# A change to a kernel

A Trainium2 kernel in raw Bass. Each change is traced through the code before it is run; then its result is given, and at the end why.

## The inputs

From the reference program:

~~~python
kernel_name = 'mk_gps_d2_gnn_r16_a26f34'
~~~

The reference program's inputs, by name, type and shape:

~~~text
x: float32 [3125, 256]
src: int32 [100000]
dst: int32 [100000]
edge_weight: float32 [100000]
L0_gnn_W_self: float32 [256, 256]
L0_gnn_W_neighbor: float32 [256, 256]
L0_gnn_bias: float32 [256]
L0_mix_W_qkv: float32 [256, 768]
L0_mix_b_qkv: float32 [768]
L0_mix_W_out: float32 [256, 256]
L0_mix_b_out: float32 [256]
L0_ffn_W1: float32 [256, 1024]
L0_ffn_b1: float32 [1024]
L0_ffn_Wg: float32 [1024, 8]
L0_ffn_bg: float32 [8]
L0_ffn_Wd: float32 [8, 1024, 256]
L0_ffn_bd: float32 [8, 256]
L1_gnn_weight: float32 [256, 256]
L1_gnn_bias: float32 [256]
L1_mix_Wq: float32 [256, 256]
L1_mix_bq: float32 [256]
L1_mix_Wk: float32 [256, 256]
L1_mix_bk: float32 [256]
L1_mix_Wv: float32 [256, 256]
L1_mix_bv: float32 [256]
L1_mix_Wo: float32 [256, 256]
L1_mix_bo: float32 [256]
L1_mix_W1: float32 [256, 1024]
L1_mix_b1: float32 [1024]
L1_mix_W2: float32 [1024, 256]
L1_mix_b2: float32 [256]
L1_mix_ln1_g: float32 [256]
L1_mix_ln1_b: float32 [256]
L1_mix_ln2_g: float32 [256]
L1_mix_ln2_b: float32 [256]
L1_ffn_Wg: float32 [256, 8]
L1_ffn_bg: float32 [8]
L1_ffn_W1: float32 [8, 256, 512]
L1_ffn_b1: float32 [8, 512]
L1_ffn_W2: float32 [8, 512, 256]
L1_ffn_b2: float32 [8, 256]
~~~

## The kernel

This version passes the check below. Parts that the changes do not touch are left out, as marked.

~~~python
import math
from contextlib import ExitStack
import concourse.bass as bass
from concourse import mybir
F32 = mybir.dt.float32
BF16 = mybir.dt.bfloat16
I32 = mybir.dt.int32
ALU = mybir.AluOpType
ACT = mybir.ActivationFunctionType
AX = mybir.AxisListType
N, E, D = 3125, 100000, 256
B = 125
NB = N // B
NT = E // B
KC = D // 128
GS, GR = 6, 6
CH = GS * GR
NTP = NT + CH
# ... lines 19 to 27 left out
G = 5
NS = NB // G
HALVES = ((0, 3 * B), (3 * B, G * B))
PT = 2 * B
# ... lines 32 to 38 stand in the diff
    eng.sem_clear(sem)
class Chain:
    def __init__(self, eng, sem):
        self.eng, self.sem, self.n = eng, sem, 0
# ... lines 43 to 46 left out
    def restart(self):
        if self.n:
            self.eng.sem_clear(self.sem)
        self.n = 0
def program(nc, a, out):
    ctx = ExitStack()
    with ctx:
        def sb(name, shape, dt=F32):
            return ctx.enter_context(nc.sbuf_tensor(name, shape, dt))
        def sem(name):
            return ctx.enter_context(nc.semaphore(name))
        def pair(name):
            return [sem(name + "0"), sem(name + "1")]
        banks = [ctx.enter_context(nc.psum_tensor(f"bank{i}", [128, 512], F32)) for i in range(8)]
        ps_agg, ps_kv = banks[0], banks[7]
        ps_t, ps_h, ps_y = banks[1:3], banks[3:5], banks[5:7]
        feat0 = nc.dram_tensor("feat0", (N, D), F32).ap()
# ... lines 64 to 69 stand in the diff
        tile_min = nc.dram_tensor("tile_min", (TR, TC), F32).ap()
# ... lines 71 to 74 left out
        iota = sb("iota", [B, B])
        base = sb("base", [B, NB])
        base_col = sb("base_col", [NB, 1])
        ones = sb("ones", [128, B])
# ... lines 79 to 85 left out
        dst_f = sb("dst_f", [B, NTP])
        w_f = sb("w_f", [B, NTP])
        src_i = sb("src_i", [B, NTP], I32)
        lo_tab = sb("lo_tab", [1, NB], I32)
        n_tab = sb("n_tab", [1, NB], I32)
        cum_tab = sb("cum_tab", [1, NB + 1], I32)
        cum_f = sb("cum_f", [1, NB + 1])
        n_f = sb("n_f", [1, NB])
# ... lines 94 to 97 left out
        oh = sb("oh", [B, CH, B])
        inv_out = sb("inv_out", [B, NB])
# ... lines 100 to 106 left out
        p_cur = sb("p_cur", [B, G])
# ... lines 108 to 125 left out
        wn = sb("wn", [128, KC, D])
        wo = sb("wo", [128, KC, D])
        kvo = sb("kvo", [128, KC, D])
        kvd = sb("kvd", [128, KC, 132])
        wg = sb("wg", [128, J0, E0])
        be = sb("be", [B, 2, D])
# ... lines 132 to 135 left out
        bias0 = bias_f[:, 0:4 * D]
# ... lines 137 to 143 stand in the diff
        row_a = cut(0, 2560).rearrange("p (i n) -> p i n", i=G)
        row_b = cut(2560, 3840).rearrange("p (i n) -> p i n", i=G)
        x1, y, f_out = (cut(n, 1280).rearrange("p (i n) -> p i n", i=G) for n in (6400, 7680, 8960))
# ... lines 147 to 151 left out
        v1 = cut(15300, G * 258).rearrange("p (i c n) -> p i c n", i=G, c=2)
# ... lines 153 to 158 stand in the diff
        bn6 = sb("bn6", [B, G, 6])
        mv = sb("mv", [B, G, 2])
        sd = sb("sd", [B, G])
        rs = sb("rs", [B, G])
# ... lines 163 to 169 left out
        def scratch(rows, at, n):
# ... lines 171 to 181 stand in the diff
        l_x, l_edge, l_w0, l_wh, l_l1, l_c, l_b1 = (
            sem(n) for n in ("x_loaded", "edges_loaded", "w_mix0_loaded", "w_hid0_loaded", "w_layer1_loaded",
# ... lines 184 to 189 left out
        blk_full, blk_stored, blk_loaded, cum_full = (
            sem(n) for n in ("block_range_made", "block_range_stored", "block_range_loaded", "chunk_sums_made"))
        feat0_full, feat0_stored = sem("feat0_made"), sem("feat0_stored")
        deg_full, deg_free, deg_ps_full = pair("degree_onehot_full"), pair("degree_onehot_free"), sem("degree_counted")
        xg_clear, w_prep, w_prep_ps, w_prep2, setup_done = (
            sem(n) for n in ("gather_buffer_clear", "w_prep", "w_prep_ps", "w_prep2", "setup_done"))
# ... lines 196 to 198 left out
        agg_full, agg_free = sem("agg_ps_full"), sem("agg_ps_free")
        t_act, t_free = pair("turned_ps_full"), pair("turned_ps_free")
        h_act, h_dve, h_free = pair("hidden_ps_full"), pair("proj_ps_full"), pair("hidden_ps_free")
        y_dve, y_free = pair("y_ps_full"), pair("y_ps_free")
        ps_full = sem("ps_stage_full")
        t_full = sem("turned_full")
        v_full = sem("vector_stage_full")
        ht_full = pair("hidden_full")
# ... lines 207 to 213 stand in the diff
            sem(n) for n in ("row_a_full", "row_a_stored", "row_a_loaded", "row_a_used"))
        rowb_full, rowb_free, rowb_in, rowb_used = (
            sem(n) for n in ("row_b_full", "row_b_stored", "row_b_loaded", "row_b_used"))
        rowx_full, rowx_free, rowx_in, rowx_used = (
            sem(n) for n in ("resid_full", "resid_stored", "resid_loaded", "resid_used"))
        pos_full, scattered, got, got_used = (
            sem(n) for n in ("positions_made", "rows_scattered", "results_gathered", "results_used"))
        routes_full, tails_stored, sorted_done, out_filled = (
            sem(n) for n in ("routes_made", "tails_stored", "results_stored", "results_filled"))
        xin_full, xin_free, yout_full, yout_free = (
            sem(n) for n in ("sorted_rows_loaded", "sorted_rows_used", "results_full", "results_out"))
        fout_full, fout_free = sem("f_out_full"), sem("f_out_stored")
        loop_a_done, loop_b_done, feat1_done = sem("loop_a_done"), sem("loop_b_done"), sem("feat1_done")
        dve_s, act_s = sem("vector_steps"), sem("scalar_steps")
        def rows(ap, s):
            return ap[ds(s * (G * B), G * B), :].rearrange("(i p) d -> p i d", p=B)
        def wview(w):
            return w.rearrange("(c p) n -> p c n", p=128)
        def row(v, p=B):
            return v.partition_broadcast(p)
# ... lines 234 to 237 left out
        def flat(ap):
            return ap.rearrange("p a d -> p (a d)")
        ctx.enter_context(nc.allow_non_contiguous_dma(reason="bias columns and block tables, a few KB"))
# ... lines 241 to 247 stand in the diff
                sp.wait_ge(routes_full, layer + 1)
                sp.wait_ge(rowx_free, 16)
                sp.wait_ge(scattered, 16 * NB * (1, 3)[layer])
# ... lines 251 to 263 left out
            sp.dma_start(wqkvs[:, :, 0:3 * D], wview(a["L0_mix_W_qkv"])).then_inc(l_w0, 16)
            sp.dma_start(wqkvs[:, :, 3 * D:4 * D], wview(a["L0_gnn_W_self"])).then_inc(l_w0, 16)
            sp.dma_start(wo[:, :, :], wview(a["L0_mix_W_out"])).then_inc(l_w0, 16)
# ... lines 267 to 273 stand in the diff
                sp.dma_start(ov[g], zeros[:, :].unsqueeze(1).to_broadcast([B, 6, D])).then_inc(out_filled, 16)
# ... lines 275 to 300 left out
            with sp.Fori(0, NS) as s:
# ... lines 302 to 305 left out
                sp.dma_start(rows(rows_a, s), row_a).then_inc(rowa_free, 16)
            take(sp, loop_a_done)
            sp.dma_start(b1_col[:, :], a["L0_ffn_b1"].rearrange("(j p) -> p j", p=128)).then_inc(l_b1, 16)
# ... lines 309 to 314 stand in the diff
            with sp.Fori(0, NS) as s:
                take(sp, rowx_used)
                sp.dma_start(x1, rows(rows_x, s)).then_inc(rowx_in, 16)
# ... lines 318 to 331 left out
            sp.dma_start(bg_bc[:, :], row(a["L1_ffn_bg"])).then_inc(l_c, 16)
# ... lines 333 to 338 stand in the diff
            with sp.Fori(0, NS) as s:
                take(sp, rowx_used)
                sp.dma_start(x1, rows(rows_x, s)).then_inc(rowx_in, 16)
# ... lines 342 to 345 left out
        def _(pool):
# ... lines 347 to 376 left out
            def gather(b, feat):
                n = pool.value_load(n_tab[0:1, ds(b, 1)], min_val=1, max_val=MAXCH)
                lo = pool.value_load(lo_tab[0:1, ds(b, 1)], min_val=0, max_val=NT - 1)
                with pool.Fori(0, n) as c:
                    t0 = nc.s_assert_within(pool.snap(lo + c * CH), 0, NT - 1,
                                            skip_runtime_bounds_check_because="a block's chunks start inside its span")
                    for k in range(GR):
                        take(pool, xg_free[k])
                        pool.tensor_copy(idx_cur[:, GS * k:GS * k + GS],
                                         src_i[:, ds(t0 + GS * k, GS)]).then_inc(idx_full, 1)
                        take(pool, idx_full)
                        for s in range(GS * k, GS * k + GS):
                            pool.indirect_dma_start(
                                xg[:, s, 0:D], None, feat,
                                bass.IndirectOffsetOnAxis(ap=idx_cur[:, s:s + 1], axis=0)).then_inc(xg_full[k], 16)
# ... lines 392 to 402 left out
            def scatter(n):
                take(pool, pos_full)
                for k in range(n):
                    for i in range(G):
                        pool.indirect_dma_start(
                            sorted_in, bass.IndirectOffsetOnAxis(ap=pos_cur[:, k, i:i + 1], axis=0),
                            y[:, i, :], None).then_inc(scattered, 16)
            def collect(s, dsts):
# ... lines 411 to 414 left out
                for k, dst in enumerate(dsts):
                    for i in range(G):
# ... lines 417 to 431 stand in the diff
# ... lines 432 to 434 left out
# ... lines 435 to 445 stand in the diff
# ... lines 446 to 450 left out
        def _(pe):
            def mm(o, w, r, first, last, check=True):
                return pe.matmul(o, w, r, start=first, stop=last, skip_group_check=not check)
            def zero(ps, cols, start, stop):
                return mm(ps[:, 0:cols], zero_w[:, :], zero_r[:, 0:cols], start, stop, False)
            def turn(ps, at, src, n=B):
                return pe.transpose(ps[:, at:at + n], src, ident[0:n, 0:n])
            def turn_rows(*srcs):
                for i in range(G):
                    take(pe, t_free[i % 2])
                    for n, src in enumerate(srcs):
                        for c in range(KC):
                            last = turn(ps_t[i % 2], B * (KC * n + c), src[:, i, 128 * c:128 * c + 128])
                    last.then_inc(t_act[i % 2], 1)
            def turned(i):
                pe.wait_ge(t_full, i + 1)
                if i == G - 1:
                    pe.sem_clear(t_full)
            def at(k, i):
                return t4[:, k, B * i:B * i + B]
# ... lines 471 to 494 left out
# ... lines 495 to 508 stand in the diff
                n = pe.value_load(n_tab[0:1, ds(b, 1)], min_val=1, max_val=MAXCH)
                take(pe, agg_free)
                zero(ps_agg, cols, True, False)
                with pe.Fori(0, n) as c:
                    take(pe, oh_full)
                    landed = pe.snap((before + first + c + 1) * (16 * GS))
                    for k in range(GR):
                        pe.wait_ge(xg_full[k], landed)
                        for s in range(GS * k, GS * k + GS):
                            last = mm(ps_agg[0:B, 0:cols], oh[:, s, :], xg[:, s, 0:cols], False, False, False)
# ... lines 519 to 524 stand in the diff
                        take(pe, h_free[half])
# ... lines 526 to 575 left out
            with pe.Fori(0, NS) as s:
                take(pe, v_full)
                turn_rows(y)
                for i in range(G):
# ... lines 580 to 584 left out
                    take(pe, y_free[i % 2])
# ... lines 586 to 592 stand in the diff
# ... lines 593 to 597 left out
                for i in range(G):
                    for c in range(KC):
# ... lines 600 to 605 stand in the diff
# ... lines 606 to 608 left out
            last.then_inc(y_dve[0], 1)
# ... lines 610 to 615 left out
# ... lines 616 to 626 stand in the diff
                    turned(i)
# ... lines 628 to 643 left out
            def project1():
                take(pe, v_full)
                turn_rows(row_b[:, :, D:2 * D])
                for i in range(G):
# ... lines 648 to 655 left out
                    last.then_inc(y_dve[i % 2], 1)
                take(pe, v_full)
                for i in range(G):
                    for c in range(KC):
# ... lines 660 to 693 stand in the diff
# ... lines 694 to 707 left out
                for i in range(G):
                    take(pe, y_free[i % 2])
                    for j in range(JF):
# ... lines 711 to 726 stand in the diff
            chain = Chain(act, act_s)
            def copy_turned(n):
                for i in range(G):
                    take(act, t_act[i % 2])
                    chain(act.activation(t4[:, 0:n, B * i:B * i + B],
                                         ps_t[i % 2][:, 0:n * B].rearrange("p (k n) -> p k n", k=n), ACT.Copy))
                    act.sem_inc(t_free[i % 2], 1)
                    act.sem_inc(t_full, 1)
                chain.restart()
            def root(o):
                take(act, act_in)
                act.activation(o, o, ACT.Sqrt).then_inc(act_out, 1)
            def exp(x):
                take(act, act_in)
                act.activation(x, x, ACT.Exp).then_inc(act_out, 1)
            def units(slot, n, b, func):
                for j in range(n):
                    for half, (lo, hi) in enumerate(HALVES):
                        take(act, h_act[half])
                        last = act.activation(ht[:, slot + j, lo:hi], ps_h[half][:, 0:hi - lo], func, bias=b(j))
                        if j < n - 1 or half == 0:
                            last.then_inc(h_free[half], 1)
                chain(last)
# ... lines 750 to 769 stand in the diff
                for e in range(E0):
                    trips = act.value_load(pair_tab[0:1, e:e + 1], min_val=1, max_val=MAXP)
                    first = act.value_load(before_tab[0:1, e:e + 1], min_val=e, max_val=ALLP - E0 + e)
                    with act.Fori(0, trips) as t:
# ... lines 774 to 790 left out
                        act.dma_start(sorted_out[ds(pair * PT, PT), :].rearrange("(i p) d -> p i d", p=B),
# ... lines 792 to 798 stand in the diff
# ... lines 799 to 807 left out
                act.activation(st[:, 3, :], st[:, 2, :], ACT.Sqrt).then_inc(act_out, 1)
# ... lines 809 to 865 stand in the diff
            chain = Chain(dve, dve_s)
            ts, tt, stt = dve.tensor_scalar, dve.tensor_tensor, dve.scalar_tensor_tensor
            def root():
                dve.sem_inc(act_in, 1)
                take(dve, act_out)
            def each(op, full, free):
                for i in range(G):
                    take(dve, full[i % 2])
                    last = op(i)
                    if i < G - 1:
                        last.then_inc(free[i % 2], 1)
                chain(last)
                dve.sem_inc(free[(G - 1) % 2], 1)
# ... lines 879 to 926 left out
            for g in range(6):
                dve.wait_ge(edge_ps_full, g + 1)
# ... lines 929 to 946 stand in the diff
            chain(ts(t_min, t_min, base_col[:, 0:1], float(B), ALU.subtract, ALU.is_lt))
# ... lines 948 to 959 left out
            chain(ts(blk[:, 1:2], blk[:, 2:3], 1.0, None, ALU.add))
# ... lines 961 to 966 stand in the diff
# ... lines 967 to 978 left out
# ... lines 979 to 1008 stand in the diff
            chain.restart()
            def onehots(b, weighted):
                n = dve.value_load(n_tab[0:1, ds(b, 1)], min_val=1, max_val=MAXCH)
                lo = dve.value_load(lo_tab[0:1, ds(b, 1)], min_val=0, max_val=NT - 1)
                chain.restart()
                with dve.Fori(0, n) as c:
                    t0 = nc.s_assert_within(dve.snap(lo + c * CH), 0, NT - 1,
                                            skip_runtime_bounds_check_because="a block's chunks start inside its span")
                    take(dve, oh_free)
                    if weighted:
                        dve.tensor_copy(w_cur[:, :], w_f[:, ds(t0, CH)])
                    chain(ts(dst_cur[:, :], dst_f[:, ds(t0, CH)], base[:, ds(b, 1)], None, ALU.subtract))
                    for s in range(CH):
                        if weighted:
                            last = ts(oh[:, s, :], iota[:, :], dst_cur[:, s:s + 1], w_cur[:, s:s + 1],
                                      ALU.is_equal, ALU.mult)
                        else:
                            last = ts(oh[:, s, :], iota[:, :], dst_cur[:, s:s + 1], None, ALU.is_equal)
                    last.then_inc(oh_full, 1)
                    chain.restart()
            def wide(t):
                return t.unsqueeze(2).to_broadcast([B, G, 8])
            def first_max(src, mask):
                chain(dve.tensor_reduce(st[:, 1, :], src, AX.X, ALU.max))
                chain(tt(mask, src, wide(st[:, 1, :]), ALU.is_ge))
                chain(stt(out=mask, in0=mask, scalar=-8.0, in1=iota[:, 0:8].unsqueeze(1).to_broadcast([B, G, 8]),
                          op0=ALU.mult, op1=ALU.add))
# ... lines 1036 to 1044 stand in the diff
                    take(dve, y_dve[i % 2])
# ... lines 1046 to 1072 left out
                chain(tt(st2[:, 0:2], st2[:, 0:2], ps_t[0][:, 0:2], ALU.add))
# ... lines 1074 to 1080 stand in the diff
            chain(ts(st2[:, 0:2], st2[:, 0:2], 1e-12, None, ALU.max))
# ... lines 1082 to 1090 left out
            dve.sem_inc(v_full, 1)
            take(dve, y_dve[1])
            chain(dve.tensor_copy(kvo[:, :, :], ps_y[1][:, :].rearrange("p (c n) -> p c n", c=KC)))
# ... lines 1094 to 1104 stand in the diff
                chain(tt(lg[:, :, :], pr, cnt[:, :].unsqueeze(1).to_broadcast([B, G, E0]), ALU.add))
# ... lines 1106 to 1138 left out
            def experts(layer):
# ... lines 1140 to 1156 left out
                dve.sem_inc(yout_free, 16)
                dve.sem_inc(sorted_done, 1)
                dve.sem_inc(got_used, 1)
# ... lines 1160 to 1174 stand in the diff
                hots(1)
# ... lines 1176 to 1191 left out
                chain(dve.tensor_copy(lu[:, :, :], gate[:, :, :]))
# ... lines 1193 to 1201 stand in the diff
                dve.tensor_copy(p_cur[:, 0:1], ones[0:B, 0:1])
            def project1(s):
                landed = dve.snap((s + 1) * (16 * G))
# ... lines 1205 to 1239 left out
                          op0=ALU.max, op1=ALU.add))
# ... lines 1241 to 1249 stand in the diff
                project1(s)
# ... lines 1251 to 1260 left out
            for h in range(4):
                p = slice(DH * h, DH * h + DH)
                kv = ps_kv[p, 0:258].rearrange("p (c n) -> p c n", c=KC)
# ... lines 1264 to 1286 stand in the diff
                for i in range(G):
# ... lines 1288 to 1291 left out
                    for c in range(KC):
# ... lines 1293 to 1319 stand in the diff
                chain(tt(y, y, across(bc[:, 2, :]), ALU.add))
                norm(y, y, bc[:, 5, :], bc[:, 6, :])
# ... lines 1322 to 1329 stand in the diff
# ... lines 1330 to 1333 left out
# ... lines 1334 to 1350 stand in the diff
                landed = dve.snap((s + 1) * (32 * G) + 16 * NB)
# ... lines 1352 to 1379 left out
~~~

## The check

Each version is built for the chip and then run in the instruction-level simulator with its race detector on. The run must end, and the outputs must be finite and agree with the reference within bounds. A version can fail by a data race, a semaphore race, a deadlock, NaN or inf, wrong values, a read of memory that it has not written, or a refusal by the build. The simulator fills memory that was never written with NaN and refuses most reads of bytes that still belong to an earlier tile. The race detector takes semaphore waits and drains, with what follows from them, as order. Queue order serves between TensorE's matmuls and transposes, except in the row-tile case below; on another engine it does not order a compute instruction's write after an earlier compute instruction's read, whatever the distance. It also counts as data races, when nothing orders them, two engines on one PSUM bank and 32-partition quadrant, reads included; two matmuls from different row tiles of one tiling mode into one bank and quadrant; and two Pool instructions in which different Q7 cores both read or both write the same 16 partitions, the cores being counted from each operand's start partition. A wait on an engine's compute instruction covers its earlier compute instructions. Most reads of SBUF or PSUM bytes last written under another tensor's name are refused, padding included.

## Change 1, to the kernel above

~~~diff
--- before.py
+++ after.py
@@ -32,7 +32,8 @@
 MAXP = -(-N // PT)
 CAP = N + PT
 ALLP = 2 * N // PT + E0
-DT = 20
+DT = 16
+AA, AB = 2, 4
 ds = bass.ds
 def take(eng, sem, n=1):
     eng.wait_ge(sem, n)
@@ -64,6 +65,8 @@
         feat1 = nc.dram_tensor("feat1", (N, D), F32).ap()
         rows_a = nc.dram_tensor("rows_a", (N, 2 * D), F32).ap()
         rows_b = nc.dram_tensor("rows_b", (N, 3 * D), F32).ap()
+        agg_rows0 = nc.dram_tensor("agg_rows0", (N, D), F32).ap()
+        agg_rows1 = nc.dram_tensor("agg_rows1", (N, D + 1), F32).ap()
         rows_x = nc.dram_tensor("rows_x", (N, D), F32).ap()
         sorted_in = nc.dram_tensor("sorted_in", (E0 * CAP, D), F32).ap()
         sorted_out = nc.dram_tensor("sorted_out", (ALLP * PT, D), F32).ap()
@@ -137,7 +140,6 @@
         bias1 = bias_f[:, 4 * D:7 * D]
         bc = bias
         bg_bc = sb("bg_bc", [B, E0])
-        b_tmp = sb("b_tmp", [B, D])
         arena = sb("arena", [128, 19020])
         def cut(at, n, parts=B):
             return arena[0:parts, at:at + n]
@@ -153,6 +155,8 @@
         t4f = cut(12740, 512, 128)
         bv_rows = cut(13252, 250, 128).rearrange("p (c n) -> p c n", c=2)
         x_big = cut(0, 6400).rearrange("p (b d) -> p b d", b=NB)
+        agg_t = sb("agg_t", [B, D + 1])
+        b_tmp = agg_t[:, 0:D]
         agg_s = sb("agg_s", [B, G, D + 1])
         kvf = cut(17740, 512, 128)
         st = sb("st", [B, 12, G])
@@ -171,11 +175,10 @@
             return xg[0:rows, at:at + n, :].rearrange("p a b -> p (a b)")
         e_i32 = [scratch(TR, 4 * i, 4)[:, 0:TC * B].bitcast(I32) for i in range(2)]
         e_f32 = [scratch(TR, 8 + 4 * i, 4)[:, 0:TC * B] for i in range(3)]
-        src_f, src_hi, src_lo = (scratch(B, n, 4)[:, 0:NT] for n in (20, 24, 28))
-        oh_f = oh[:, :, :].rearrange("p a b -> p (a b)")
-        oh_lo = [oh_f[:, 2000 * i:2000 * i + DT * B // 2].bitcast(BF16).rearrange("p (t l) -> p t l", t=DT)
-                 for i in range(2)]
-        oh_hi = [oh_f[:, 2000 * i + 1250:2000 * i + 1250 + DT * NB // 2].bitcast(BF16)
+        src_hi, src_lo = cut(2560, NT), cut(2560 + NT, NT)
+        oh_lo = [cut(2560 + 2 * NT + i * (DT * B // 2), DT * B // 2).bitcast(BF16)
+                 .rearrange("p (t l) -> p t l", t=DT) for i in range(2)]
+        oh_hi = [cut(8960 + i * (DT * NB // 2), DT * NB // 2).bitcast(BF16)
                  .rearrange("p (t l) -> p t l", t=DT) for i in range(2)]
         range_t = scratch(NB, 0, 16)
         t_min, t_max, t_msk, t_val, t_iot = (range_t[:, NT * i:NT * i + NT] for i in range(5))
@@ -207,7 +210,7 @@
         act_in, act_out = sem("act_in"), sem("act_out")
         sums_full = sem("sums_over_nodes_full")
         k4_full, k4_used = sem("key4_full"), sem("keys_used")
-        agg_s_full, aggs_full = sem("agg_rows_full"), sem("agg_sums_full")
+        aggt_free, aggs_ready, aggs_in = sem("agg_rows_stored"), sem("step_aggs_stored"), sem("step_aggs_loaded")
         w_full, w_free = pair("expert_w_full"), pair("expert_w_free")
         xa_in, xa_used = sem("x_rows_loaded"), sem("x_rows_used")
         rowa_full, rowa_free, rowa_in, rowa_used = (
@@ -241,7 +244,7 @@
         block = ctx.enter_context(nc.Block())
         @block.sync
         def _(sp):
-            for s in (rowa_free, rowb_free, fout_free, rowx_free, yout_free):
+            for s in (rowa_free, rowb_free, fout_free, rowx_free, yout_free, aggt_free):
                 sp.sem_inc(s, 16)
             sp.sem_inc(xin_free, 1)
             def sorted_rows(layer):
@@ -267,7 +270,7 @@
             sp.dma_start(b1_col[:, 0:KC], a["L0_mix_b_qkv"][2 * D:3 * D].rearrange("(c p) -> p c", p=128)).then_inc(l_w0, 16)
             sp.dma_start(bias0[:, 0:3 * D], row(a["L0_mix_b_qkv"])).then_inc(l_w0, 16)
             sp.dma_start(bias0[:, 3 * D:], row(a["L0_gnn_bias"])).then_inc(l_w0, 16)
-            sp.dma_start(b_tmp[:, :], row(a["L0_mix_b_out"])).then_inc(l_w0, 16)
+            sp.dma_start(b_tmp, row(a["L0_mix_b_out"])).then_inc(l_w0, 16)
             sp.wait_ge(const_full, 1)
             ov = sorted_out.rearrange("(g i p) d -> g p i d", p=B, i=6)
             for g in range(ALLP // 3):
@@ -309,6 +312,8 @@
             with sp.Fori(0, NS) as s:
                 take(sp, rowa_used)
                 sp.dma_start(row_a, rows(rows_a, s)).then_inc(rowa_in, 16)
+                take(sp, aggs_ready)
+                sp.dma_start(agg_s[:, :, 0:D], rows(agg_rows0, s)).then_inc(rowa_in, 16)
                 take(sp, rowx_full)
                 sp.dma_start(rows(rows_x, s), x1).then_inc(rowx_free, 16)
             sorted_rows(0)
@@ -333,6 +338,14 @@
             with sp.Fori(0, NS) as s:
                 take(sp, rowb_used)
                 sp.dma_start(row_b, rows(rows_b, s)).then_inc(rowb_in, 16)
+                take(sp, rowx_full)
+                sp.dma_start(rows(rows_x, s), x1).then_inc(rowx_free, 16)
+            with sp.Fori(0, NS) as s:
+                take(sp, rowx_used)
+                take(sp, rowx_free, 16)
+                sp.dma_start(x1, rows(rows_x, s)).then_inc(aggs_in, 16)
+                take(sp, aggs_ready)
+                sp.dma_start(agg_s[:, :, :], rows(agg_rows1, s)).then_inc(aggs_in, 16)
                 take(sp, rowx_full)
                 sp.dma_start(rows(rows_x, s), x1).then_inc(rowx_free, 16)
             sorted_rows(1)
@@ -417,15 +430,17 @@
                         pool.indirect_dma_start(
                             dst[:, i, :], None, sorted_out,
                             bass.IndirectOffsetOnAxis(ap=pos_get[:, k, i:i + 1], axis=0)).then_inc(got, 16)
-            with pool.Fori(0, G) as b:
+            with pool.Fori(0, AA * NS) as b:
                 gather(b, feat0)
             for e in range(2):
                 expert_w(0, e)
-            with pool.Fori(0, NS - 1) as s:
-                with pool.Fori(0, 4) as i:
-                    gather(s * G + G + i, feat0)
+            with pool.Fori(0, NS - 2) as s:
+                with pool.Fori(0, AB) as i:
+                    gather(s * AB + AA * NS + i, feat0)
                 scatter(1)
-                gather(s * G + G + 4, feat0)
+            with pool.Fori(AA * NS + AB * (NS - 2), NB) as b:
+                gather(b, feat0)
+            scatter(1)
             scatter(1)
             for e in range(2, E0):
                 expert_w(0, e)
@@ -435,11 +450,10 @@
             for e in range(2):
                 expert_w(1, e)
             take(pool, feat1_done)
-            with pool.Fori(0, G) as b:
+            with pool.Fori(0, AB * NS + 1) as b:
                 gather(b, feat1)
-            with pool.Fori(0, NS - 1) as s:
-                with pool.Fori(0, G) as i:
-                    gather(s * G + G + i, feat1)
+            with pool.Fori(AB * NS + 1, NB) as b:
+                gather(b, feat1)
                 scatter(2)
             scatter(2)
             for e in range(2, E1):
@@ -495,14 +509,6 @@
             for c in range(KC):
                 last = mm(ps_t[0][0:B, 0:D], bv_rows[:, c, :], wo[:, c, :], c == 0, c == KC - 1)
             last.then_inc(w_prep_ps, 1)
-            zero(ps_kv, NB, True, False)
-            with pe.Fori(0, NT // DT // 2) as i:
-                for j in range(2):
-                    take(pe, deg_full[j])
-                    for t in range(DT):
-                        last = mm(ps_kv[0:B, 0:NB], oh_lo[j][:, t, :], oh_hi[j][:, t, :], False, False, False)
-                    last.then_inc(deg_free[j], 1)
-            zero(ps_kv, NB, False, True).then_inc(deg_ps_full, 1)
             take(pe, setup_done)
             def aggregate(b, cols, before):
                 first = pe.value_load(cum_tab[0:1, ds(b, 1)], min_val=0, max_val=MAXCH * NB)
@@ -519,6 +525,12 @@
                         last.then_inc(xg_free[k], 1)
                     zero(ps_agg, cols, False, False).then_inc(oh_free, 1)
                 zero(ps_agg, cols, False, True).then_inc(agg_full, 1)
+            def degrees():
+                for j in range(2):
+                    take(pe, deg_full[j])
+                    for t in range(DT):
+                        last = mm(ps_kv[0:B, 0:NB], oh_lo[j][:, t, :], oh_hi[j][:, t, :], False, False, False)
+                    last.then_inc(deg_free[j], 1)
             def hidden(w, slot, k0=0):
                 for j in range(w.shape[2] // 128):
                     for half, (lo, hi) in enumerate(HALVES):
@@ -586,7 +598,7 @@
                     for c in range(KC):
                         last = mm(ps_y[i % 2][0:B, :], at(c, i), wqkvs[:, c, 512:1024], c == 0, c == 1)
                     last.then_inc(y_dve[i % 2], 1)
-                aggregate(s, D, 0)
+                aggregate(s * AA, D, 0)
                 take(pe, k4_full)
                 take(pe, v_full)
                 take(pe, t_free[0])
@@ -600,6 +612,7 @@
                         last = mm(ps_kv[:, D * c:D * c + D], ek[:, i, 128 * c:128 * c + 128], f_out[:, i, :],
                                   False, False, False)
                 last.then_inc(k4_used, 1)
+                aggregate(s * AA + 1, D, 0)
             zero(ps_kv, 512, False, True).then_inc(sums_full, 1)
             take(pe, v_full)
             take(pe, y_free[0])
@@ -616,11 +629,12 @@
             last.then_inc(y_dve[1], 1)
             pe.wait_ge(l_wh, 64)
             pe.wait_ge(l_l1, 16 * 7)
-            zero(ps_kv, 258, True, False)
+            zero(ps_kv, NB, True, False)
             def layer0(s, more):
                 def agg(i):
-                    if more:
-                        aggregate(s * G + G + i, D, 0)
+                    if i < more:
+                        aggregate(s * AB + AA * NS + i, D, 0)
+                    degrees()
                 take(pe, v_full)
                 turn_rows(agg_s, row_a[:, :, D:2 * D])
                 for i in range(G):
@@ -660,34 +674,29 @@
                         last = mm(ps_kv[:, 129 * c:129 * c + 129], ek[:, i, 128 * c:128 * c + 128], v1[:, i, c, :],
                                   False, False, False)
                 last.then_inc(k4_used, 1)
-            with pe.Fori(0, NS - 1) as s:
-                layer0(s, True)
-            layer0(NS - 1, False)
+            with pe.Fori(0, NS - 2) as s:
+                layer0(s, AB)
+            layer0(NS - 2, AB - 1)
+            layer0(NS - 1, 0)
+            zero(ps_kv, NB, False, True).then_inc(deg_ps_full, 1)
             experts(0, lambda e: w_h, lambda e: wd_sb[e % 2], J0)
+            zero(ps_kv, 258, True, False)
             with pe.Fori(0, NS):
                 project1()
             zero(ps_kv, 258, False, True).then_inc(sums_full, 1)
-            take(pe, v_full)
             total = pe.value_load(cum_tab[0:1, NB:NB + 1], min_val=NB, max_val=MAXCH * NB)
-            with pe.Fori(0, G) as i:
-                aggregate(i, D + 1, total)
             pe.wait_ge(l_c, 16 * 14)
-            def layer1(s, more):
+            def mixer(s):
                 def agg(i):
-                    if more:
-                        aggregate(s * G + G + i, D + 1, total)
+                    aggregate(s * AB + i, D + 1, total)
                 take(pe, v_full)
-                turn_rows(agg_s, row_b[:, :, 2 * D:3 * D])
+                turn_rows(row_b[:, :, 2 * D:3 * D])
                 for i in range(G):
                     turned(i)
                     take(pe, h_free[i % 2])
                     for c in range(KC):
-                        last = mm(ps_h[i % 2][0:B, 132 * c:132 * c + 132], at(2 + c, i), kvd[:, c, :], True, True)
+                        last = mm(ps_h[i % 2][0:B, 132 * c:132 * c + 132], at(c, i), kvd[:, c, :], True, True)
                     last.then_inc(h_dve[i % 2], 1)
-                    take(pe, y_free[i % 2])
-                    for c in range(KC):
-                        last = mm(ps_y[i % 2][0:B, 0:D], at(c, i), wn[:, c, :], c == 0, c == 1)
-                    last.then_inc(y_dve[i % 2], 1)
                 agg(0)
                 take(pe, v_full)
                 turn_rows(y)
@@ -711,16 +720,29 @@
                         last = mm(ps_y[i % 2][0:B, 0:D], ht[:, j, B * i:B * i + B], w2m[:, j, :], j == 0, j == JF - 1)
                     last.then_inc(y_dve[i % 2], 1)
                 agg(3)
+            def graph(aggs):
+                take(pe, v_full)
+                turn_rows(agg_s)
+                for i in range(G):
+                    turned(i)
+                    take(pe, y_free[i % 2])
+                    for c in range(KC):
+                        last = mm(ps_y[i % 2][0:B, 0:D], at(c, i), wn[:, c, :], c == 0, c == 1)
+                    last.then_inc(y_dve[i % 2], 1)
+                for b in aggs:
+                    aggregate(b, D + 1, total)
                 take(pe, v_full)
                 turn_rows(y)
                 for i in range(G):
                     turned(i)
                 gates(lambda j, i: at(j, i), KC)
                 ranks()
-                agg(4)
-            with pe.Fori(0, NS - 1) as s:
-                layer1(s, True)
-            layer1(NS - 1, False)
+            with pe.Fori(0, NS) as s:
+                mixer(s)
+            with pe.Fori(AB * NS, NB - 2) as b:
+                graph((b,))
+            graph((NB - 2, NB - 1))
+            graph(())
             experts(1, lambda e: w1e_sb[e % 2], lambda e: w2e_sb[e % 2], J1)
         @block.scalar
         def _(act):
@@ -750,20 +772,18 @@
                 act.sem_inc(h_free[1], 1)
                 act.sem_inc(ht_full[slot // 4], 1)
                 chain.restart()
-            def keep_aggregate(i):
+            def keep_aggregate(b, ap):
+                cols = ap.shape[1]
                 take(act, agg_full)
-                chain(act.activation(agg_s[:, i, :] if isinstance(i, int) else flat(agg_s[:, ds(i, 1), :]),
-                                     ps_agg[0:B, 0:D + 1], ACT.Copy))
+                take(act, aggt_free, 16)
+                chain(act.activation(agg_t[:, 0:cols], ps_agg[0:B, 0:cols], ACT.Copy))
                 act.sem_inc(agg_free, 1)
-                act.sem_inc(aggs_full, 1)
+                act.dma_start(ap[ds(b * B, B), :], agg_t[:, 0:cols]).then_inc(aggt_free, 16)
                 chain.restart()
-            def keep_aggregate0(i):
-                take(act, agg_full)
-                chain(act.activation(agg_s[:, i, 0:D] if isinstance(i, int) else flat(agg_s[:, ds(i, 1), 0:D]),
-                                     ps_agg[0:B, 0:D], ACT.Copy))
-                act.sem_inc(agg_free, 1)
-                act.sem_inc(aggs_full, 1)
-                chain.restart()
+            def step_ready():
+                take(act, aggt_free, 16)
+                act.sem_inc(aggt_free, 16)
+                act.sem_inc(aggs_ready, 1)
             def experts(layer, n, b):
                 act.wait_ge(routes_full, layer + 1)
                 act.wait_ge(out_filled, 16 * (ALLP // 3))
@@ -792,7 +812,6 @@
                                       y_out).then_inc(yout_free, 16)
                         chain.restart()
             root(rs_all[:, :])
-            root(inv_out[:, :])
             with act.Fori(0, NS) as s:
                 copy_turned(2)
                 take(act, act_in)
@@ -809,57 +828,69 @@
                 chain.restart()
                 take(act, act_in)
                 act.activation(ek[:, :, D:2 * D], ek[:, :, 0:D], ACT.Square).then_inc(k4_full, 1)
-                keep_aggregate0(s)
+                for i in range(AA):
+                    keep_aggregate(s * AA + i, agg_rows0)
+            step_ready()
             root(st2[:, 0:2])
             act.wait_ge(l_b1, 16)
-            def layer0(more):
+            def layer0(s, more):
                 def agg(i):
-                    if more:
-                        keep_aggregate0(i)
+                    if i < more:
+                        keep_aggregate(s * AB + AA * NS + i, agg_rows0)
                 copy_turned(4)
                 agg(0)
                 root(sd[:, :])
                 copy_turned(2)
                 units(0, J0, lambda j: b1_col[:, j:j + 1], ACT.Gelu)
                 exp(lt[:, :, :])
-                for i in range(1, G):
+                for i in range(1, AB):
                     agg(i)
+                if more:
+                    step_ready()
             def project1():
                 root(sd[:, :])
                 copy_turned(2)
                 exp(ek[:, :, :])
-            with act.Fori(0, NS - 1) as s:
-                layer0(True)
-            layer0(False)
+            with act.Fori(0, NS - 2) as s:
+                layer0(s, AB)
+            layer0(NS - 2, AB - 1)
+            layer0(NS - 1, 0)
+            root(inv_out[:, :])
             experts(0, J0, lambda e, j: b1_col[:, j:j + 1])
             with act.Fori(0, NS):
                 project1()
-            with act.Fori(0, G) as i:
-                keep_aggregate(i)
             act.wait_ge(l_c, 16 * 14)
             act.wait_ge(l_l1, 16 * 7)
-            def layer1(more):
+            def mixer(s):
                 def agg(i):
-                    if more:
-                        keep_aggregate(i)
-                root(sd[:, :])
-                copy_turned(4)
+                    keep_aggregate(s * AB + i, agg_rows1)
+                copy_turned(2)
                 agg(0)
                 copy_turned(2)
-                exp(row_a[:, :, D:2 * D])
                 agg(1)
                 root(sd[:, :])
                 copy_turned(2)
                 units(0, JF, lambda j: b1_col[:, j:j + 1], ACT.Relu)
                 agg(2)
                 root(sd[:, :])
+                agg(3)
+            def graph(aggs, more):
                 root(sd[:, :])
-                agg(3)
                 copy_turned(2)
-                agg(4)
-            with act.Fori(0, NS - 1) as s:
-                layer1(True)
-            layer1(False)
+                exp(row_a[:, :, D:2 * D])
+                root(sd[:, :])
+                for b in aggs:
+                    keep_aggregate(b, agg_rows1)
+                if more:
+                    step_ready()
+                copy_turned(2)
+            with act.Fori(0, NS) as s:
+                mixer(s)
+            step_ready()
+            with act.Fori(AB * NS, NB - 2) as b:
+                graph((b,), True)
+            graph((NB - 2, NB - 1), True)
+            graph((), False)
             experts(1, J1, lambda e, j: b1e_col[:, e, j:j + 1])
         @block.vector
         def _(dve):
@@ -929,18 +960,12 @@
                 ps = ps_h[g % 2][0:B, 0:4 * TR].rearrange("p (c q) -> p c q", c=4)
                 c0 = 4 * (g % 2)
                 view = lambda t: t[:, 0:NT].rearrange("p (q c) -> p c q", c=TC)[:, c0:c0 + 4, :]
-                if g // 2 == 1:
-                    dve.tensor_copy(view(src_i), ps)
-                chain(dve.tensor_copy(view((dst_f, src_f, w_f)[g // 2]), ps))
+                chain(dve.tensor_copy(view((dst_f, src_i, w_f)[g // 2]), ps))
                 if g < 4:
                     dve.sem_inc(edge_ps_free, 1)
             dve.wait_ge(minmax_stored, 32)
             dve.sem_inc(scratch_free, 1)
             dve.sem_inc(tabs_full, 1)
-            big = 12582912.0
-            chain(ts(src_hi, src_f, 1.0 / B, 0.004 - 0.5, ALU.mult, ALU.add))
-            chain(ts(src_hi, src_hi, big, -big, ALU.add, ALU.add))
-            chain(stt(out=src_lo, in0=src_hi, scalar=-float(B), in1=src_f, op0=ALU.mult, op1=ALU.add))
             dve.wait_ge(minmax_loaded, 32)
             take(dve, tile_iota)
             chain(ts(t_msk, t_max, base_col[:, 0:1], None, ALU.is_ge))
@@ -961,6 +986,13 @@
             chain(dve.tensor_copy(blk_i[:, 0:2], blk[:, 0:2]))
             dve.sem_inc(blk_full, 1)
             chain.restart()
+            dve.sem_inc(xg_clear, 1)
+            dve.wait_ge(blk_loaded, 32)
+            chain(dve.memset(cum_f[:, :], 0.0))
+            chain(dve.tensor_copy(n_f[:, :], n_tab[:, :]))
+            chain(dve.tensor_tensor_scan(cum_f[:, 1:NB + 1], ones[0:1, 0:NB], n_f[:, :], 0.0, ALU.mult, ALU.add))
+            chain(dve.tensor_copy(cum_tab[:, :], cum_f[:, :]))
+            dve.sem_inc(cum_full, 1)
             dve.wait_ge(l_w0, 112)
             dve.sem_inc(w_prep, 1)
             wq4 = wqkvs[:, :, 0:512].rearrange("p c (h n) -> p c h n", h=2)
@@ -979,30 +1011,9 @@
             take(dve, w_prep_ps)
             sv = wqkvs[:, :, 3 * D:4 * D]
             chain(tt(sv, sv, ps_y[1][:, :].rearrange("p (c n) -> p c n", c=KC), ALU.add))
-            chain(tt(b_tmp[:, :], b_tmp[:, :], ps_t[0][0:B, 0:D], ALU.add))
-            chain(tt(bias0[:, 3 * D:], bias0[:, 3 * D:], b_tmp[:, :], ALU.add))
+            chain(tt(b_tmp, b_tmp, ps_t[0][0:B, 0:D], ALU.add))
+            chain(tt(bias0[:, 3 * D:], bias0[:, 3 * D:], b_tmp, ALU.add))
             chain.restart()
-            for j in range(2):
-                dve.sem_inc(deg_free[j], 1)
-            with dve.Fori(0, NT // DT // 2) as i:
-                for j in range(2):
-                    take(dve, deg_free[j])
-                    t0 = i * 2 * DT + j * DT
-                    for o, dig, n in ((oh_lo[j], src_lo, B), (oh_hi[j], src_hi, NB)):
-                        last = tt(o, iota[:, 0:n].unsqueeze(1).to_broadcast([B, DT, n]),
-                                  dig[:, ds(t0, DT)].unsqueeze(2).to_broadcast([B, DT, n]), ALU.is_equal)
-                    last.then_inc(deg_full[j], 1)
-            take(dve, deg_ps_full)
-            dve.sem_inc(xg_clear, 1)
-            chain(ts(inv_out[:, :], ps_kv[0:B, 0:NB], 1.0, None, ALU.max))
-            root()
-            chain(dve.reciprocal(inv_out[:, :], inv_out[:, :]))
-            dve.wait_ge(blk_loaded, 32)
-            chain(dve.memset(cum_f[:, :], 0.0))
-            chain(dve.tensor_copy(n_f[:, :], n_tab[:, :]))
-            chain(dve.tensor_tensor_scan(cum_f[:, 1:NB + 1], ones[0:1, 0:NB], n_f[:, :], 0.0, ALU.mult, ALU.add))
-            chain(dve.tensor_copy(cum_tab[:, :], cum_f[:, :]))
-            dve.sem_inc(cum_full, 1)
             chain(dve.memset(st2[:, :], 0.0))
             dve.sem_inc(setup_done, 1)
             dve.sem_inc(xa_used, 1)
@@ -1036,9 +1047,9 @@
                 chain(dve.tensor_reduce(st[:, 2, :], mask, AX.X, ALU.min))
                 chain(tt(mask, mask, wide(st[:, 2, :]), ALU.is_equal))
             with dve.Fori(0, NS) as s:
-                onehots(s, True)
                 take(dve, xa_in, 32)
                 dve.sem_inc(v_full, 1)
+                onehots(s * AA, True)
                 for i in range(G):
                     take(dve, h_dve[i % 2])
                     tt(row_b[:, i, 0:512], ps_h[i % 2][0:B, :], bias0[:, 0:512], ALU.add).then_inc(h_free[i % 2], 1)
@@ -1074,7 +1085,7 @@
                 dve.sem_inc(t_free[0], 1)
                 take(dve, k4_used)
                 dve.sem_inc(xa_used, 1)
-                chain.restart()
+                onehots(s * AA + 1, True)
             take(dve, sums_full)
             dve.sem_inc(loop_a_done, 1)
             root()
@@ -1094,11 +1105,23 @@
             dve.sem_inc(y_free[1], 1)
             take(dve, rowa_free, 16)
             dve.sem_inc(rowa_used, 1)
-            dve.wait_ge(aggs_full, G)
-            dve.sem_clear(aggs_full)
             dve.wait_ge(l_wh, 64)
             dve.wait_ge(l_l1, 16 * 7)
+            big = 12582912.0
+            chain(dve.tensor_copy(src_lo, src_i[:, 0:NT]))
+            chain(ts(src_hi, src_lo, 1.0 / B, 0.004 - 0.5, ALU.mult, ALU.add))
+            chain(ts(src_hi, src_hi, big, -big, ALU.add, ALU.add))
+            chain(stt(out=src_lo, in0=src_hi, scalar=-float(B), in1=src_lo, op0=ALU.mult, op1=ALU.add))
+            for j in range(2):
+                dve.sem_inc(deg_free[j], 1)
             chain.restart()
+            def degrees(t0):
+                for j in range(2):
+                    take(dve, deg_free[j])
+                    for o, dig, n in ((oh_lo[j], src_lo, B), (oh_hi[j], src_hi, NB)):
+                        last = tt(o, iota[:, 0:n].unsqueeze(1).to_broadcast([B, DT, n]),
+                                  dig[:, ds(t0 + j * DT, DT)].unsqueeze(2).to_broadcast([B, DT, n]), ALU.is_equal)
+                    last.then_inc(deg_full[j], 1)
             def positions(s, masks):
                 take(dve, ps_full)
                 pr = ps_t[0][0:B, 0:E0 * G].rearrange("p (i e) -> p i e", i=G)
@@ -1160,15 +1183,16 @@
                 dve.sem_inc(rowx_used, 1)
             def layer0(s, more):
                 def hots(i):
-                    if more:
-                        onehots(s * G + G + i, True)
-                take(dve, rowa_in, 16)
+                    if i < more:
+                        onehots(s * AB + AA * NS + i, True)
+                    degrees(s * (NT // NS) + i * (2 * DT))
+                take(dve, rowa_in, 32)
                 dve.sem_inc(v_full, 1)
                 hots(0)
                 take(dve, rowx_free, 16)
                 each(lambda i: tt(x1[:, i, :], ps_y[i % 2][0:B, 0:D], row_a[:, i, 0:D], ALU.add), y_dve, y_free)
                 dve.sem_inc(rowx_full, 1)
-                if more:
+                if not isinstance(s, int) or s < NS - 1:
                     dve.sem_inc(rowa_used, 1)
                 norm(y, x1)
                 dve.sem_inc(v_full, 1)
@@ -1193,9 +1217,6 @@
                 positions(s, (lu[:, :, :],))
                 for i in range(2, G):
                     hots(i)
-                if more:
-                    dve.wait_ge(aggs_full, G)
-                    dve.sem_clear(aggs_full)
                 chain.restart()
                 landed = (s + 1) * (16 * G)
                 dve.wait_ge(scattered, landed if isinstance(s, int) else dve.snap(landed))
@@ -1241,9 +1262,14 @@
                 dve.sem_inc(v_full, 1)
                 take(dve, k4_used)
                 chain.restart()
-            with dve.Fori(0, NS - 1) as s:
-                layer0(s, True)
-            layer0(NS - 1, False)
+            with dve.Fori(0, NS - 2) as s:
+                layer0(s, AB)
+            layer0(NS - 2, AB - 1)
+            layer0(NS - 1, 0)
+            take(dve, deg_ps_full)
+            chain(ts(inv_out[:, :], ps_kv[0:B, 0:NB], 1.0, None, ALU.max))
+            root()
+            chain(dve.reciprocal(inv_out[:, :], inv_out[:, :]))
             routes(1)
             experts(0)
             with dve.Fori(0, NS) as s:
@@ -1264,23 +1290,11 @@
                 dve.tensor_copy(kvd[p, :, DH * h:DH * h + DH], kv[:, :, DH * h:DH * h + DH])
                 last = dve.tensor_copy(kvd[p, :, 128 + h:129 + h], kv[:, :, 128:129])
             chain(last)
-            dve.sem_inc(v_full, 1)
             chain.restart()
-            with dve.Fori(0, G) as i:
-                onehots(i, False)
-            dve.wait_ge(aggs_full, G)
-            dve.sem_clear(aggs_full)
             dve.wait_ge(l_c, 16 * 14)
-            def layer1(s, more):
+            def mixer(s):
                 def hots(i):
-                    if more:
-                        onehots(s * G + G + i, False)
-                chain(ts(sd[:, :], agg_s[:, :, D], 1.0, None, ALU.max))
-                root()
-                chain(dve.reciprocal(rs[:, :], sd[:, :]))
-                for i in range(G):
-                    last = ts(agg_s[:, i, 0:D], agg_s[:, i, 0:D], rs[:, i:i + 1], None, ALU.mult)
-                chain(last)
+                    onehots(s * AB + i, False)
                 take(dve, rowb_in, 16)
                 dve.sem_inc(v_full, 1)
                 hots(0)
@@ -1293,27 +1307,17 @@
                         last = tt(y[:, i, 128 * c:128 * c + 128].rearrange("p (h n) -> p h n", h=4),
                                   num[:, c, 0:128].rearrange("p (h n) -> p h n", h=4),
                                   lt[:, i, 4 * c:4 * c + 4].unsqueeze(2).to_broadcast([B, 4, DH]), ALU.mult)
-                    last.then_inc(h_free[i % 2], 1)
-                    take(dve, y_dve[i % 2])
-                    last = tt(row_a[:, i, 0:D], ps_y[i % 2][0:B, 0:D], bc[:, 0, :], ALU.add)
                     if i < G - 1:
-                        last.then_inc(y_free[i % 2], 1)
-                chain(last)
-                dve.sem_inc(y_free[0], 1)
+                        last.then_inc(h_free[i % 2], 1)
+                chain(last)
+                dve.sem_inc(h_free[0], 1)
                 dve.sem_inc(v_full, 1)
-                chain(ts(row_a[:, :, D:2 * D], row_a[:, :, 0:D], 0.0, None, ALU.min))
-                dve.sem_inc(act_in, 1)
                 hots(1)
                 take(dve, rowx_free, 16)
                 each(lambda i: tt(x1[:, i, :], ps_y[i % 2][0:B, 0:D], row_b[:, i, D:2 * D], ALU.add), y_dve, y_free)
                 chain(tt(x1, x1, across(bc[:, 1, :]), ALU.add))
-                take(dve, act_out)
                 norm(x1, x1, bc[:, 3, :], bc[:, 4, :])
                 dve.sem_inc(v_full, 1)
-                chain(stt(out=row_a[:, :, 0:D], in0=row_a[:, :, 0:D], scalar=0.0, in1=row_a[:, :, D:2 * D],
-                          op0=ALU.max, op1=ALU.add))
-                chain(stt(out=row_b[:, :, 0:D], in0=row_a[:, :, 0:D], scalar=-1.0, in1=row_b[:, :, 0:D],
-                          op0=ALU.add, op1=ALU.add))
                 hots(2)
                 hots(3)
                 each(lambda i: tt(y[:, i, :], ps_y[i % 2][0:B, 0:D], x1[:, i, :], ALU.add), y_dve, y_free)
@@ -1322,8 +1326,32 @@
                 chain(tt(x1, y, row_b[:, :, 0:D], ALU.add))
                 dve.sem_inc(rowx_full, 1)
                 dve.sem_inc(rowb_used, 1)
+                chain.restart()
+            def graph(s, aggs):
+                take(dve, aggs_in, 32)
+                chain(ts(sd[:, :], agg_s[:, :, D], 1.0, None, ALU.max))
+                root()
+                chain(dve.reciprocal(rs[:, :], sd[:, :]))
+                for i in range(G):
+                    last = ts(agg_s[:, i, 0:D], agg_s[:, i, 0:D], rs[:, i:i + 1], None, ALU.mult)
+                chain(last)
+                dve.sem_inc(v_full, 1)
+                each(lambda i: tt(row_a[:, i, 0:D], ps_y[i % 2][0:B, 0:D], bc[:, 0, :], ALU.add), y_dve, y_free)
+                chain(ts(row_a[:, :, D:2 * D], row_a[:, :, 0:D], 0.0, None, ALU.min))
+                dve.sem_inc(act_in, 1)
+                for b in aggs:
+                    onehots(b, False)
+                take(dve, act_out)
+                chain(stt(out=row_a[:, :, 0:D], in0=row_a[:, :, 0:D], scalar=0.0, in1=row_a[:, :, D:2 * D],
+                          op0=ALU.max, op1=ALU.add))
+                chain(stt(out=x1, in0=row_a[:, :, 0:D], scalar=-1.0, in1=x1, op0=ALU.add, op1=ALU.add))
+                dve.sem_inc(rowx_full, 1)
+                landed = s * (32 * G) + 16 * NB
+                dve.wait_ge(scattered, landed if isinstance(s, int) else dve.snap(landed))
+                dve.tensor_copy(p_cur[:, 0:1], ones[0:B, 0:1])
                 norm(y, x1)
                 dve.sem_inc(v_full, 1)
+                dve.sem_inc(rowx_used, 1)
                 take(dve, ps_full)
                 pg = ps_t[0][0:B, 0:8 * G].rearrange("p (i e) -> p i e", i=G)
                 chain(tt(lg[:, :, :], pg, bg_bc[:, :].unsqueeze(1).to_broadcast([B, G, 8]), ALU.add))
@@ -1334,17 +1362,15 @@
                 chain(tt(gate[:, :, :], lt[:, :, :], lu[:, :, :], ALU.add))
                 dve.sem_inc(v_full, 1)
                 positions(s, (lt[:, :, :], lu[:, :, :]))
-                hots(4)
-                if more:
-                    dve.wait_ge(aggs_full, G)
-                    dve.sem_clear(aggs_full)
                 chain.restart()
-                landed = (s + 1) * (32 * G) + 16 * NB
-                dve.wait_ge(scattered, landed if isinstance(s, int) else dve.snap(landed))
-                dve.tensor_copy(p_cur[:, 0:1], ones[0:B, 0:1])
-            with dve.Fori(0, NS - 1) as s:
-                layer1(s, True)
-            layer1(NS - 1, False)
+            with dve.Fori(0, NS) as s:
+                mixer(s)
+            dve.sem_inc(rowx_used, 1)
+            with dve.Fori(0, NS - 2) as s:
+                graph(s, (s + AB * NS,))
+            graph(NS - 2, (NB - 2, NB - 1))
+            graph(NS - 1, ())
+            take(dve, rowx_used)
             routes(2)
             experts(1)
             with dve.Fori(0, NS) as s:
~~~

### Trace

1. Hunks in order.
 - DT 20→16, new AA=2, AB=4.
 - New DRAM `agg_rows0` (N,256), `agg_rows1` (N,257).
 - `b_tmp` becomes a view of the new SBUF `agg_t` [B,257].
 - `src_hi`, `src_lo`, `oh_lo`, `oh_hi` move from xg/oh scratch into `arena`.
 - `aggt_free`, `aggs_ready`, `aggs_in` replace `agg_s_full`, `aggs_full`.
 - SP: aggregates load into `agg_s` for layer 0; layer 1 becomes two loops.
 - Pool: new gather/scatter split.
 - PE: degree counting moves into layer 0 on `ps_kv`; `layer1` splits into `mixer` and `graph`.
 - ACT: `keep_aggregate` stores to DRAM, with `step_ready`; the `inv_out` root moves.
 - DVE: `src_f` is dropped, degrees are interleaved, `layer1` is split, block tables move earlier.

2. Arena ranges. `row_a` is 0–2560, `row_b` 2560–6400, `x1` 6400–7680, `y` 7680–8960, `f_out` 8960–10240. `src_hi` is 2560–3360 and `src_lo` 3360–4160. `oh_lo` is 4160–5160 and 5160–6160. `oh_hi` is 8960–9160 and 9160–9360. All sit inside `row_b` and `f_out`. Bitcast sizes: 1000 fp32 = 2000 bf16 = 16·125; 200 = 400 bf16 = 16·25. Does loop A still use these? DVE writes `src_lo` after `take(dve, sums_full)`, when PE's reads of `f_out` are over. The printed layer 0 touches `row_a`, `x1`, `y`. Its left-out lines are not printed. No conflict is visible.

3. Degree coverage. `degrees(s * (NT // NS) + i * (2 * DT))` gives s·160 + i·32 for i 0..4: s=0 covers 0..159, s=2 covers 320..479, s=4 ends at 799. PE's `agg(i)` calls `degrees()` whatever `more` is, so both sides make 25 calls if PE has its five `agg` calls per step, as the former five aggregates required. Both place degrees after the aggregate.

4. `ps_kv`. PE opens it with `zero(ps_kv, NB, True, False)` before layer 0 and closes after `layer0(NS - 1, 0)`, incrementing `deg_ps_full`. DVE reads `inv_out` from it before `routes(1)`. Can the later `zero(ps_kv, 258, True, False)` overtake that read? PE's `experts(0)` needs rows that SP loads after `sp.wait_ge(routes_full, layer + 1)`, following the DVE read. The order holds. The Trainium skill's PSUM page says a first matmul clears bits over the whole bank and its quadrants; the two groups do not overlap in time, so no partial sum is lost.

5. ACT's `root(inv_out)` is after layer 0 and before experts; DVE's `root()` sits at the same point. The pairing stays aligned. The users of `inv_out` are left out.

6. Source indices. `src_i` is now written straight from PSUM with `chain(dve.tensor_copy(...))` and later cast to `src_lo`. Values below 3125 are exact. The in-place `stt` reads and writes the same elements.

7. `xg_clear` is raised after `blk_full`. Are xg scratch readers finished? `range_t` work is chained before it, and src/degree data no longer lives there. The wait on `blk_loaded` is now before `l_w0`; SP's lines for it are left out, and nothing printed makes them depend on `w_prep`.

8. Is `b_tmp` safe under the name `agg_t`? ACT first writes `agg_t` after `agg_full`, which PE raises after `take(pe, setup_done)`; DVE's `b_tmp` reads are chained before `setup_done`. Space: 1028 bytes replace 1024.

9. Layer 0 block lists. Loop A handles 0..9 on all engines. Then s·4+10+i for s=0..2 gives 10..21, and `layer0(NS - 2, AB - 1)` gives 22, 23, 24. Pool gathers 0..9, 10..21, 22..24; scatters are 3+1+1=5. Cumulative `landed` values on PE follow this order.

10. `aggs_ready`: one after loop A, four from layer 0, against SP's five takes. Step 1 needs blocks 5..9, step 2 10..14 (stored up to 17), step 3 15..19 (up to 21), step 4 20..24 (up to 24). Could the next increment precede SP's clear? ACT must pass `copy_turned(4)`, which needs `rowa_in` at 32, so SP had taken it. That same dependency protects `agg_s` against overwrite before PE's transpose.

11. `aggt_free`: initial 16, taken before each `agg_t` write; the store follows a chained activation. `step_ready` waits for the full 16, then restores it. The DMA page states that only the full 16 means landed; that is what is waited for.

12. Loop A ordering: DVE builds the block after `v_full`. With one chunk, `take(dve, oh_free)` needs only the previous aggregate. Would two chunks jam? Yes, as PE would want `h_free` first. The earlier code had `onehots(s, True)` before `v_full`, which would jam for blocks 0..4 with two chunks also; and 4000 edges per block on average is 32 tiles against CH=36. Block 24 matters similarly in step 15.

13. Layer 1 mixer: blocks 0..19. DVE raises `v_full` three times. ACT makes three `copy_turned(2)` and two roots, matching the two norms. The removed `v_full` after `kvd` is covered by mixer's first `v_full`, raised after `chain(last)`. `h_free[0]` is the i=4 slot, raised after the chain.

14. SP's second loop: `rowx_used` gets one increment plus five; SP takes five and DVE the sixth. `take(sp, rowx_free, 16)` puts the x1 load after the previous store. DVE's next `rowx_used` comes after `norm(y, x1)`, so x1 is not reloaded under a read. `aggs_in` reaches 32 with both loads landed. `aggs_ready`: 1+3+1=5; step 4's blocks 20..24 are stored before the last.

15. Graph with blocks 23 and 24. Does a cycle form? PE's aggregate(24) takes `agg_free`, which ACT gives only after `root(sd)`; that root needs DVE's norm, after `onehots(24)`. With one chunk, DVE needs only block 23's `oh_free`, builds, and moves on; the root runs, ACT keeps 23, PE proceeds. With two chunks it would hang. Block 24 averages 32 tiles, within 36, so one chunk is expected.

16. Pool in layer 1: gathers 0..20, then 21..24 each with a scatter, then a final scatter. Graph s waits for s·160+400 before writing `y`. At s=3 that is three layer-1 scatters; the third follows gather(23), which needs only 22's slots freed. At s=4 scatter 3 follows gather(24), already consumable. The wait also guards `pos_cur`.

17. Values: `x1 = y + row_b` is stored, then `x1 + elu` is formed. It is the old sum in another order.

18. Weighing: block 24's double aggregate and arena reuse under left-out layer 0 lines are the riskiest. The riskiest new access, SP's overwrite of `agg_s`, is closed by `take(sp, aggs_ready)`. No printed line leads to a failure; the forecast is that the check passes.

Verdict before the run: it passes the check (chance of passing: 77 in 100).

### Result

The version passed the check.

## Why change 1 passed

A near version failed with a semaphore race:

~~~text
SemaphoreRace: DVE (I-11375) increments semaphore 166:vector_stage_full from 0 to 1 but is not ordered after PE (I-5377), which cleared it: on hardware the increment may land before that and be discarded.
~~~

From that version to this one:

~~~diff
--- before.py
+++ after.py
@@ -685,5 +685,4 @@
                 project1()
             zero(ps_kv, 258, False, True).then_inc(sums_full, 1)
-            take(pe, v_full)
             total = pe.value_load(cum_tab[0:1, NB:NB + 1], min_val=NB, max_val=MAXCH * NB)
             pe.wait_ge(l_c, 16 * 14)
@@ -1292,5 +1291,4 @@
                 last = dve.tensor_copy(kvd[p, :, 128 + h:129 + h], kv[:, :, 128:129])
             chain(last)
-            dve.sem_inc(v_full, 1)
             chain.restart()
             dve.wait_ge(l_c, 16 * 14)
~~~

The easiest place to break is the start of layer 1. Before the change, DVE raised `v_full` after `chain(last)` on `kvd`, and PE took it before its `aggregate(i, D + 1, total)` loop. DVE then sat in `dve.wait_ge(aggs_full, G)`. Those sums exist only after PE's take, so the next `v_full` increment came after PE's clear.

The change removes that loop and that wait. With the pair `dve.sem_inc(v_full, 1)` and `take(pe, v_full)` kept, DVE's next increment in `mixer` follows only `dve.wait_ge(l_c, 16 * 14)` and `take(dve, rowb_in, 16)`, and nothing printed there depends on PE's clear. That fits the message: DVE increments `vector_stage_full` "but is not ordered after PE (I-5377), which cleared it". It names the semaphore and engines. Tying the instructions to this pair rests on the differing lines.

This version drops both halves. The previous take of `v_full` is then in PE's `project1`, ahead of `last.then_inc(k4_used, 1)`. DVE runs `take(dve, k4_used)` before it leaves its own `project1`, so the increment in `mixer` is ordered after that clear. `kvd` stays covered, because the same increment follows `chain(last)`. The rule, that an increment must be ordered after a clear or may be discarded, comes from the message.

On a chip. No chip run of this version is shown, and a pass in the simulator leaves that open.

The trace in hindsight. The forecast was right. Step 13 came nearest: "covered by mixer's first `v_full`" closes the data order on `kvd`. No step asked whether a DVE increment of `v_full` is ordered after PE's previous clear there, so the `k4_used` link was not found.

Step 16 is false in "At s=4 scatter 3 follows gather(24)". The wait is 4·160+400 = 1040, four layer-1 scatters, and the fourth follows `gather(24)`; the third follows `gather(23)`, as the step itself says.

Steps 2, 3, 5 and 7 rested partly on left-out lines. Steps 12 and 15 took one chunk per block from an average of 32 tiles. The pass settles these for the simulated inputs; two chunks in block 24 were not run.

To carry over. When a change removes work between two handshakes on a semaphore that is waited for and then cleared, find the remaining wait that orders each next increment after the previous clear, as well as the data order the handshake gave.
